# A change to a kernel

A Trainium2 kernel in Tile for eight cores. Each change is traced through the code before it is run; then its result is given, and at the end why.

## The inputs

From the reference program:

~~~python
kernel_name = 'mk_cond_seq_d2_seqx_r4_732997'
~~~

The reference program's inputs, by name, type and shape, before any split over the cores:

~~~text
x: bfloat16 [32, 256, 256]
cond_2048: bfloat16 [32, 512]
mask_BxSx1_fk1: bfloat16 [32, 256, 1]
mask_BxS_ff1: bfloat16 [32, 256]
L0_cond_ln_w: bfloat16 [256]
L0_cond_ln_b: bfloat16 [256]
L0_cond_Wq: bfloat16 [256, 256]
L0_cond_bq: bfloat16 [256]
L0_cond_Wk: bfloat16 [256, 256]
L0_cond_bk: bfloat16 [256]
L0_cond_Wv: bfloat16 [256, 256]
L0_cond_bv: bfloat16 [256]
L0_cond_W_emb: bfloat16 [512, 512]
L0_cond_b_emb: bfloat16 [512]
L0_cond_ln2_w: bfloat16 [256]
L0_cond_ln2_b: bfloat16 [256]
L0_cond_W_out: bfloat16 [256, 256]
L0_cond_b_out: bfloat16 [256]
L1_cond_norm_w: bfloat16 [256]
L1_cond_norm_b: bfloat16 [256]
L1_cond_q_w: bfloat16 [256, 256]
L1_cond_q_b: bfloat16 [256]
L1_cond_k_w: bfloat16 [256, 256]
L1_cond_k_b: bfloat16 [256]
L1_cond_v_w: bfloat16 [256, 256]
L1_cond_v_b: bfloat16 [256]
L1_cond_emb_w: bfloat16 [512, 512]
L1_cond_emb_b: bfloat16 [512]
L1_cond_sb_norm_w: bfloat16 [256]
L1_cond_sb_norm_b: bfloat16 [256]
L1_cond_out_w: bfloat16 [256, 256]
L1_cond_out_b: bfloat16 [256]
~~~

## The kernel

This version passes the check below. Parts that the changes do not touch are left out, as marked.

~~~python
import concourse.tile as tile
from concourse import mybir
from concourse.libnrt import PhysicalAddress, get_dma_mask_from_physical, logical_to_physical_core_id
from concourse.masks import make_identity
BF = mybir.dt.bfloat16
F32 = mybir.dt.float32
AF = mybir.ActivationFunctionType
ALU = mybir.AluOpType
SHARD = ("core_a", "core_b", "hbm")
EPS = 1e-5
NB = 4
L0, L1 = "L0_cond_", "L1_cond_"
SPLIT = (0,)
FILL = (0, 0, 0, 2)
LIMIT = 128 * 8 * NB * 50
OFFSETS = (0.0, 9.0, 16.0, 24.0)
PULL = 0.003
CHOICE = {}
NUDGE = {}
def input_shard_spec():
    return {
        "x": (SHARD, None, None),
        "cond_2048": (SHARD, None),
        "mask_BxSx1_fk1": (SHARD, None, None),
        "mask_BxS_ff1": (SHARD, None),
    }
class Plan:
    HOP = {"PE": 0.2, "DVE": 0.16, "ACT": 0.15, "Pool": 0.1, "SP": 0.65, "DMA": 1.5, "NET": 1.3}
    OWN = {"PE": 0.0, "DVE": 0.13, "ACT": 0.15, "Pool": 0.06, "SP": 0.0, "DMA": 0.0, "NET": 0.0}
    TICK, PHASE, WARM_COLUMNS = 3.41333, 8.66, 3060
    def __init__(self, slots):
        self.ops = []
        self.slots = dict(slots)
        self.pool_of = {}
        self.parts = {}
        self.where = {}
    def rotating(self, name, pool):
        self.pool_of[name] = (pool, "y", "s") if pool == "m" else (pool,)
    def op(self, eng, cost, fn, r=(), w=(), b=0, lag=None, base=0.0, alt=(), cols=None, warm=None, drain=0.0):
        i = len(self.ops)
        deps = set()
        for t in r:
            for wr, rd in self._touching(t):
                deps.update(wr)
        for t in w:
            for wr, rd in self._touching(t):
                deps.update(wr)
                deps.update(rd)
        for t in w:
            n, p = self._split(t)
            parts = self.parts.setdefault(n, {})
            if p is None:
                parts.clear()
            parts[p] = ([i], [])
        for t in r:
            n, p = self._split(t)
            self.parts.setdefault(n, {}).setdefault(p, ([], []))[1].append(i)
        bufs = {t[0] if isinstance(t, tuple) else t for t in (*r, *w)}
        self.ops.append(dict(eng=eng, cost=cost, fn=fn, alts=[(eng, cost, fn), *alt], deps=deps - {i}, bufs=[x for x in bufs if x in self.pool_of], cols=cost * 1200 if cols is None else cols, still=cols is not None and cols < 200, warm=warm or cost * 0.61, drain=drain, w=tuple(w), b=b, lag=lag, base=base))
        return i
    @staticmethod
    def _split(t):
        return t if isinstance(t, tuple) else (t, None)
    def _touching(self, t):
        n, p = self._split(t)
        return [v for k, v in self.parts.get(n, {}).items() if p is None or k is None or k == p]
    def lag(self, i, j):
        a = self.ops[i]
        if a["lag"] is not None:
            return a["lag"]
        return self.OWN[a["eng"]] if a["eng"] == self.ops[j]["eng"] else self.HOP[a["eng"]]
    def on_array(self, o, t, columns):
        tick = int((t + self.PHASE) / self.TICK)
        if o["still"]:
            columns[tick] = columns.get(tick, 0.0) + o["cols"]
            return t + o["cost"]
        left = 1.0
        while True:
            cost = o["cost"]
            if columns.get(tick - 1, 0.0) >= self.WARM_COLUMNS:
                cost = o["warm"] * (1.0 if columns.get(tick - 2, 0.0) >= self.WARM_COLUMNS else 0.82)
            edge = (tick + 1) * self.TICK - self.PHASE
            if t + left * cost <= edge:
                columns[tick] = columns.get(tick, 0.0) + left * o["cols"]
                return t + left * cost
            part = (edge - t) / cost
            columns[tick] = columns.get(tick, 0.0) + part * o["cols"]
            left -= part
            t = edge
            tick += 1
    def schedule(self, offsets, pull=0.0, choice=None, nudge=None):
        ops = self.ops
        n = len(ops)
        succ = [[] for _ in range(n)]
        for j, o in enumerate(ops):
            o["eng"], o["cost"], o["fn"] = o["alts"][0]
            for i in o["deps"]:
                succ[i].append(j)
        tail = [0.0] * n
        for i in range(n - 1, -1, -1):
            tail[i] = ops[i]["cost"] + max([self.lag(i, j) + tail[j] for j in succ[i] if ops[j]["b"] == ops[i]["b"]], default=0.0)
        nudge = nudge or {}
        choice = choice or {}
        key = [offsets[o["b"]] - tail[i] + o["base"] + nudge.get(i, 0.0) for i, o in enumerate(ops)]
        columns = {}
        left = [len(o["deps"]) for o in ops]
        preds = [sorted(o["deps"]) for o in ops]
        reader = {}
        gaps = {"DVE": [], "ACT": [], "Pool": []}
        scores = False
        touches, holds, free_at = {}, {}, {p: [0.0] * k for p, k in self.slots.items()}
        for o in ops:
            for x in o["bufs"]:
                touches[x] = touches.get(x, 0) + 1
        clock = {e: 0.0 for e in self.HOP}
        pending = [i for i in range(n) if not left[i]]
        order, self.end = [], {}
        def slot(x):
            best = None
            for q in self.pool_of[x]:
                m = min(free_at[q], default=float("inf"))
                if best is None or m < best[0]:
                    best = (m, q)
                if scores:
                    break
            return best
        def place(i, e, cost):
            t = 0.0
            for p in preds[i]:
                o = ops[p]
                lag = o["lag"] if o["lag"] is not None else self.OWN[e] if o["eng"] == e else self.HOP[o["eng"]]
                t = max(t, self.end[p] + lag)
            for x in ops[i]["bufs"]:
                if x not in holds:
                    t = max(t, slot(x)[0])
                elif e != "PE" and x in reader and reader[x][0] != e:
                    t = max(t, reader[x][1])
            for g0, g1 in gaps.get(e, ()):
                u = max(g0, t)
                if u + cost <= g1:
                    return u
            return max(clock[e], t)
        while pending:
            best = None
            for i in pending:
                k = choice.get(i, 0)
                e, cost, _ = ops[i]["alts"][k]
                t = place(i, e, cost)
                v = (t + pull * key[i], key[i], i, k, t)
                if best is None or v < best:
                    best = v
            _, _, i, k, t = best
            assert t < float("inf"), "no order fits the buffers"
            o = ops[i]
            o["eng"], o["cost"], o["fn"] = e, _, _ = o["alts"][k]
            for x in o["bufs"]:
                if x not in holds:
                    m, q = slot(x)
                    free_at[q].remove(m)
# ... lines 160 to 187 left out
    def emit(self):
        for i in self.schedule(OFFSETS, PULL, CHOICE, NUDGE):
            self.ops[i]["fn"]()
def kernel(tc, ins, outs):
# ... lines 192 to 199 left out
    ):
        every = [cp.tile([128, 8, 512], BF, name=f"every{b}") for b in range(NB - 1)]
        every.append([cp.tile([128, 8, 256], BF, name=f"every{NB - 1}_{t}") for t in range(2)])
        redo = [cp.tile([128, 8, 512], BF, name=f"redo{b}") for b in range(NB)]
        flags = cp.tile([128, 8, 2], F32, name="flags")
# ... lines 205 to 210 left out
def build(nc, tc, cc, ins, out, every, redo, flags, cp, pools):
    V, G, A, T, S = nc.vector, nc.gpsimd, nc.scalar, nc.tensor, nc.sync
    pid_sp = S.partition_id()
    P = Plan(dict(e=8, s=2, y=1, m=3))
    tiles = {}
    stage = [0]
    def sb(name, shape, dt=BF):
        if name not in tiles:
            tiles[name] = cp.tile(shape, dt, name=name)
        return tiles[name]
    def rot(name, pool, shape, dt):
        P.rotating(name, pool)
        key = (stage[0], name)
        def get():
            if key not in tiles:
                q = P.where.get(name, pool)
                tiles[key] = pools[q].tile(shape, dt, name="r_" + q, tag=q)
            return tiles[key]
        return get
    rank = [0]
    lanes = []
    def load(eng, dst, src, w, us=0.02, cost=0.38):
        rank[0] += 1
        e = {"SP": S, "ACT": A, "Pool": G}[eng]
        w = w if isinstance(w, list) else [w]
        r = []
        if eng != "Pool":
            r = [f"lane{lanes[-8]}"] if len(lanes) >= 8 else []
            lanes.append(rank[0])
        cost = {"SP": cost, "ACT": 0.72, "Pool": cost + 0.12}[eng]
        lag = (4.2 if eng == "Pool" else 2.13) + us - cost
        P.op(eng, cost, lambda: e.dma_start(out=dst, in_=src), r=r, w=[*w, f"lane{rank[0]}"], lag=lag, base=-20000.0 + 100.0 * rank[0])
    xs = sb("xs", [128, NB, 2, 256])
    x = [xs[:, b] for b in range(NB)]
    recips = sb("recips", [128, NB, 50], F32)
    vA, vB, vC = sb("vA", [6, 128]), sb("vB", [24, 128]), sb("vC", [14, 128])
    w = [sb(f"w{l}", [128, 2, 768]) for l in range(2)]
    wo = [sb(f"wo{l}", [128, 2, 256]) for l in range(2)]
    we = [sb(f"we{l}", [128, 4, 512]) for l in range(2)]
    rw = [sb(f"rw{l}", [128, 256]) for l in range(2)]
    rf, wf = sb("rf", [128, 256]), sb("wf", [128, 2, 768])
    orow = sb("orow", [128, 2, 256])
    ob = sb("ob", [128, 256])
    xr = [sb(f"xr_{b}", [128, 2, 256], F32) for b in range(NB)]
    ones2 = sb("ones", [128, 256])
    ones = ones2[:, 0:128]
    ident = sb("ident", [128, 128])
    bmask, bm = sb("bmask", [128, 128]), sb("bm", [128, 2, 128])
    mk = [sb(f"mk{l}", [128, NB, 2]) for l in range(2)]
    mhalf = sb("mhalf", [128, 2], F32)
    warm = sb("warm", [128, 1], F32)
    zero = sb("zero", [128, 1], F32)
    eo = sb("eo", [128, 2], F32)
    def load_x(a, e):
        load("SP", xs[:, a:e], ins["x"][a:e].rearrange("b (p j) d -> p b j d", j=2), [f"x{b}" for b in range(a, e)], 0.4 * (e - a))
    def load_rows(t, name, r0, src, eng, n=2):
        load(eng, t[r0:r0 + n, :], ins[src][:].rearrange("(c p) -> c p", p=128), (name, r0))
    def load_w(l, i, src, eng="SP"):
        load(eng, w[l][:, :, i * 256:(i + 1) * 256], ins[src][:].rearrange("(c p) n -> p c n", p=128), (f"w{l}", i), 0.38, 0.72)
    def load_k(t, name, src, eng="SP"):
        load(eng, t[:], ins[src].rearrange("(c p) n -> p c n", p=128), name, 0.38 if t.shape[1] == 2 else 1.56, 0.72)
    def load_row(l, src, eng):
        load(eng, rw[l][0:1, :], ins[src][:].unsqueeze(0), f"rw{l}")
    def load_bias(t, name, src, eng):
        load(eng, t[0:1], ins[src][:].unsqueeze(0).unsqueeze(1).to_broadcast([1, 2, 256]), name)
    P.op("DVE", 0.05, lambda: V.memset(warm[:], 0.0), w=["warm"], base=-1000)
    P.op("Pool", 1.48, lambda: None, w=["entry"], base=-30000)
    P.op("Pool", 0.05, lambda: G.memset(zero[:], 0.0), w=["zero"], base=-1000)
    P.op("Pool", 0.5, lambda: make_identity(nc, ident[:]), w=["ident"], base=-1001)
    P.op("DVE", 0.05, lambda: V.memset(mhalf[:], -0.5), w=["mhalf"], base=-1000)
    for l in range(2):
        P.op("DVE", 0.14, lambda l=l: V.memset(rw[l][:], 0.0), w=[f"rw{l}"], base=-990 + l)
    P.op("DVE", 0.14, lambda: V.memset(rf[:], 0.0), w=["rf"], base=-980)
    P.op("DVE", 0.28, lambda: V.memset(orow[:], 0.0), w=["orow0"], base=-990)
    def mk_ones():
        V.memset(ones2[:], 0.0)
        V.memset(ones2[0:1, :], 1.0)
    P.op("DVE", 0.53, mk_ones, w=["ones"], base=-900)
    def mk_bmask():
        V.memset(bmask[:], 0.0)
        for h in range(4):
            V.memset(bmask[32 * h:32 * h + 32, 32 * h:32 * h + 32], 1.0)
    P.op("DVE", 0.35, mk_bmask, w=["bmask"], base=-900)
    load_x(0, 1)
    load_rows(vA, "vA", 0, L0 + "ln_w", "ACT")
    load("Pool", vB[8:24, :], ins["cond_2048"][:].rearrange("b (k p) -> (b k) p", p=128), ("vB", 8))
    load_w(0, 1, L0 + "Wk")
    load_rows(vA, "vA", 2, L0 + "ln_b", "ACT")
    load("Pool", mk[0][:], ins["mask_BxSx1_fk1"].rearrange("b (p j) o -> p b (j o)", j=2), "mk0", 0.2, 0.64)
    load_x(1, NB)
    load_rows(vA, "vA", 4, L0 + "bq", "ACT")
    load_rows(vB, "vB", 0, L0 + "ln2_w", "Pool")
    load_w(0, 2, L0 + "Wv")
    load_w(0, 0, L0 + "Wq")
    load_row(0, L0 + "bv", "ACT")
    P.op("ACT", 1.45, lambda: A.activation(warm[:], warm[:], AF.Exp), r=["warm"], w=["warm"], base=-20000 + 100 * rank[0] + 50)
    load_rows(vB, "vB", 2, L0 + "ln2_b", "SP")
    load_rows(vB, "vB", 4, L0 + "b_emb", "SP", 4)
    load_k(we[0], "we0", L0 + "W_emb")
    load_k(wo[0], "wo0", L0 + "W_out")
    load_bias(orow, "orow0", L0 + "b_out", "SP")
    load_rows(vC, "vC", 0, L1 + "norm_w", "SP")
    load_rows(vC, "vC", 2, L1 + "norm_b", "SP")
    load_rows(vC, "vC", 12, L1 + "q_b", "SP")
    load_w(1, 0, L1 + "q_w")
    load_w(1, 1, L1 + "k_w")
    load_rows(vC, "vC", 4, L1 + "sb_norm_w", "SP")
    load_rows(vC, "vC", 6, L1 + "sb_norm_b", "SP")
    load_rows(vC, "vC", 8, L1 + "emb_b", "SP", 4)
    load_w(1, 2, L1 + "v_w")
    load("SP", mk[1][:], ins["mask_BxS_ff1"].rearrange("b (p j) -> p b j", j=2), "mk1", 0.02)
    load_row(1, L1 + "v_b", "SP")
    load_k(we[1], "we1", L1 + "emb_w")
    load_k(wo[1], "wo1", L1 + "out_w")
    load("SP", ob[:], ins[L1 + "out_b"][:].unsqueeze(0).to_broadcast([128, 256]), "ob")
    vx0 = [sb(f"vx0_{b}", [128, 2, 2, 130]) for b in range(NB)]
    vx1 = [sb(f"vx1_{b}", [128, 2, 16, 17]) for b in range(NB)]
    attx = [sb(f"attx{b}", [128, 2, 132]) for b in range(NB)]
    em = [sb(f"em{l}", [128, NB, 2], F32) for l in range(2)]
    mm = [sb(f"mm{l}", [128, NB, 2], F32) for l in range(2)]
    for l in range(2):
        mt = sb(f"mt{l}", [128, NB, 2], F32)
        P.op("Pool", 0.16, lambda l=l, mt=mt: G.tensor_scalar(mt[:], mk[l][:], 1e6, -1e6, op0=ALU.mult, op1=ALU.add), r=[f"mk{l}"], w=[f"mt{l}"])
        P.op("ACT", 0.1, lambda l=l, mt=mt: A.activation(em[l][:], mt[:], AF.Exp), r=[f"mt{l}"], w=[f"em{l}"])
        P.op("Pool", 0.16, lambda l=l: G.tensor_tensor(mm[l][:], em[l][:], mk[l][:], op=ALU.mult), r=[f"em{l}", f"mk{l}"], w=[f"mm{l}"])
    for b in range(NB):
        P.op("Pool", 0.13, lambda b=b: G.tensor_copy(vx0[b][:, :, :, 128:129].rearrange("p t g o -> p t (g o)"), em[0][:, b, :].unsqueeze(2).to_broadcast([128, 2, 2])),
             r=["em0"], w=[(f"vx0_{b}", "m")], b=b)
        P.op("Pool", 0.15, lambda b=b: G.tensor_copy(vx1[b][:, :, :, 16:17].rearrange("p t h o -> p t (h o)"), em[1][:, b, :].unsqueeze(2).to_broadcast([128, 2, 16])),
             r=["em1"], w=[(f"vx1_{b}", "m")], b=b)
    def mk_eo():
        idv = ident[:].rearrange("p (a e i) -> p e a i", e=2, i=16)
        for e in range(2):
            V.tensor_reduce(eo[:, e:e + 1], idv[:, e], axis=mybir.AxisListType.XY, op=ALU.add)
    P.op("DVE", 0.27, mk_eo, r=["ident"], w=["eo"])
    def to_cols(vt, name, n):
        c = sb("cols_" + name, [128, n], F32)
        pt = rot("pt_" + name, "m", [128, 64], BF)
        P.op("PE", 0.11, lambda: T.transpose(pt()[:, 0:n], vt[0:n, :], ident[0:n, 0:n]), r=[name, "ident"], w=["pt_" + name], cols=n)
        P.op("DVE", 0.08, lambda: V.tensor_copy(c[:], pt()[:, 0:n]), r=["pt_" + name], w=["cols_" + name])
        return c
    cA, cB, cC = to_cols(vA, "vA", 6), to_cols(vB, "vB", 24), to_cols(vC, "vC", 14)
    lnw, lnb = (cA[:, 0:2], cC[:, 0:2]), (cA[:, 2:4], cC[:, 2:4])
    lnc = ("cols_vA", "cols_vC")
    ebq = sb("ebq", [128, 2], F32)
    P.op("ACT", 0.1, lambda: A.activation(ebq[:], cA[:, 4:6], AF.Exp), r=["cols_vA"], w=["ebq"])
    for g in range(2):
        P.op("DVE", 0.165, lambda g=g: V.tensor_scalar(bm[:, g], bmask[:], ebq[:, g:g + 1], None, op0=ALU.mult), r=["bmask", "ebq"], w=[("bm", g)],
             alt=[("Pool", 0.4, lambda g=g: G.tensor_scalar(bm[:, g], bmask[:], ebq[:, g:g + 1], zero[:], op0=ALU.mult, op1=ALU.add))])
    def indicator(b):
        for g in range(2):
            G.tensor_copy(attx[b][:, g, 128:132], bm[:, g, 0:128:32])
    for b in range(NB):
        P.op("Pool", 0.26, lambda b=b: indicator(b), r=["bm"], w=[(f"attx{b}", "i")], b=b)
    lnbh = sb("lnbh", [128, 2])
    P.op("DVE", 0.07, lambda: V.tensor_copy(lnbh[:], lnb[1]), r=[lnc[1]], w=["lnbh"])
    for i in range(3):
        def on_dve(i=i):
            for c in range(2):
                V.tensor_scalar(wf[:, c, i * 256:i * 256 + 256], w[1][:, c, i * 256:i * 256 + 256], lnw[1][:, c:c + 1], None, op0=ALU.mult)
        def on_pool(i=i):
            for c in range(2):
                G.tensor_scalar(wf[:, c, i * 256:i * 256 + 256], w[1][:, c, i * 256:i * 256 + 256], lnw[1][:, c:c + 1], zero[:], op0=ALU.mult, op1=ALU.add)
        P.op("Pool", 1.06, on_pool, r=[("w1", i), lnc[1], "zero"], w=[("wf", i)], alt=[("DVE", 0.4, on_dve)])
    pr = rot("pr", "m", [128, 2, 256], F32)
    bq1 = sb("bq1", [128, 2], F32)
    def shift():
        for c in range(2):
            T.matmul(pr()[0:1, 0], lnbh[:, c:c + 1], w[1][:, c, 512:768], start=(c == 0), stop=(c == 1))
        for d in range(2):
            for c in range(2):
                T.matmul(pr()[:, 1, d:d + 1], w[1][:, c, d * 128:d * 128 + 128], lnbh[:, c:c + 1], start=(c == 0), stop=(c == 1))
    P.op("PE", 0.53, shift, r=["lnbh", ("w1", 0), ("w1", 2)], w=["pr"], cols=516)
    P.op("DVE", 0.335, lambda: V.tensor_tensor(rf[0:1, :], pr()[0:1, 0], rw[1][0:1, :], op=ALU.add), r=["pr", "rw1", "rf"], w=["rf"])
    P.op("DVE", 0.07, lambda: V.tensor_tensor(bq1[:], pr()[:, 1, 0:2], cC[:, 12:14], op=ALU.add), r=["pr", "cols_vC"], w=["bq1"])
    us, thc, scT = sb("us", [128, 16], F32), sb("thc", [128, 16], F32), sb("scT", [128, 16])
    P.op("DVE", 0.08, lambda: V.tensor_scalar(us[:], cB[:, 8:24], 0.5, None, op0=ALU.mult), r=["cols_vB"], w=["us"])
    P.op("ACT", 0.11, lambda: A.activation(thc[:], us[:], AF.Tanh), r=["us"], w=["thc"])
    P.op("DVE", 0.09, lambda: V.scalar_tensor_tensor(scT[:], thc[:], 1.0, us[:], op0=ALU.add, op1=ALU.mult), r=["us", "thc"], w=["scT"])
    emb = {}
    for l, (lw, lb, eb, dep) in enumerate(((cB[:, 0:2], cB[:, 2:4], cB[:, 4:8], "cols_vB"), (cC[:, 4:6], cC[:, 6:8], cC[:, 8:12], "cols_vC"))):
        pe = rot(f"pe{l}", "m", [128, 4, NB], F32)
        def mm_e(l=l, pe=pe):
            for m in range(4):
                for k in range(4):
                    T.matmul(pe()[:, m], we[l][:, k, m * 128:m * 128 + 128], scT[:, k:16:4], start=(k == 0), stop=(k == 3))
        P.op("PE", 0.38, mm_e, r=["scT", f"we{l}"], w=[f"pe{l}"], cols=64)
        es = sb(f"es{l}", [128, 4, NB], F32)
        P.op("DVE", 0.1, lambda l=l, pe=pe, es=es, eb=eb: V.tensor_tensor(es[:], pe()[:], eb.unsqueeze(2).to_broadcast([128, 4, NB]), op=ALU.add),
             r=[f"pe{l}", dep], w=[f"es{l}"])
        hw = sb(f"hw{l}", [128, 4], F32)
        tb = sb(f"tb{l}", [128, 2, NB], F32)
        Am, Bm = sb(f"Am{l}", [128, 2, NB], F32), sb(f"Bm{l}", [128, 2, NB], F32)
        cols = [128, 2, NB]
        def halves(hw=hw, lw=lw, lb=lb):
            G.tensor_scalar(hw[:, 0:2], lw, 0.5, 0.0, op0=ALU.mult, op1=ALU.add)
            G.tensor_scalar(hw[:, 2:4], lb, 0.5, 0.0, op0=ALU.mult, op1=ALU.add)
        P.op("Pool", 0.3, halves, r=[dep], w=[f"hw{l}"])
        P.op("DVE", 0.09, lambda hw=hw, tb=tb, es=es: V.scalar_tensor_tensor(tb[:], es[:, 0:2], 1.0, hw[:, 2:4].unsqueeze(2).to_broadcast(cols), op0=ALU.add, op1=ALU.mult),
             r=[f"es{l}", f"hw{l}"], w=[f"tb{l}"])
        P.op("DVE", 0.09, lambda hw=hw, Am=Am, es=es: V.scalar_tensor_tensor(Am[:], es[:, 0:2], 1.0, hw[:, 0:2].unsqueeze(2).to_broadcast(cols), op0=ALU.add, op1=ALU.mult),
             r=[f"es{l}", f"hw{l}"], w=[(f"AB{l}", 0)])
        P.op("DVE", 0.09, lambda Bm=Bm, tb=tb, es=es: V.scalar_tensor_tensor(Bm[:], es[:, 2:4], 0.5, tb[:], op0=ALU.mult, op1=ALU.add),
             r=[f"es{l}", f"tb{l}"], w=[(f"AB{l}", 1)])
        emb[l] = (Am, Bm)
    BOTH = (0, 1)
    HALVES = [(0,), (1,)]
    def rng(ts):
        return ts[0], ts[-1] + 1
    def layernorm(src, sname, tag, b, ts):
        st, mv = sb(f"st_{tag}", [128, 2, 6], F32), sb(f"mv_{tag}", [128, 2, 2], F32)
        ve, rs, ng = sb(f"ve_{tag}", [128, 2], F32), sb(f"rs_{tag}", [128, 2], F32), sb(f"ng_{tag}", [128, 2], F32)
        z = sb(f"z_{b}", [128, 2, 256])
        st2 = sb("st2", [128, 2, 6], F32)
        a, e = rng(ts)
        k = ts[0]
        for t in ts:
            if (tag, t) == (f"n1_{NB - 1}_1", 1) and stage[0] == 0:
                for q in range(2):
                    P.op("DVE", 0.2, lambda t=t, q=q: V.bn_stats(st2[:, q], src[:, t, q * 128:q * 128 + 128]), r=[(sname, (t, 2 * q))], w=[(f"st_{tag}", (t, q))], b=b)
                P.op("DVE", 0.08, lambda t=t: V.bn_aggr(mv[:, t], st2[:]), r=[(f"st_{tag}", (t, q)) for q in range(2)], w=[(f"mv_{tag}", t)], b=b)
                continue
            P.op("DVE", 0.335, lambda t=t: V.bn_stats(st[:, t], src[:, t]), r=[(sname, t)], w=[(f"st_{tag}", t)], b=b)
            P.op("DVE", 0.075, lambda t=t: V.bn_aggr(mv[:, t], st[:, t]), r=[(f"st_{tag}", t)], w=[(f"mv_{tag}", t)], b=b)
        P.op("DVE", 0.07, lambda: V.tensor_scalar(ve[:, a:e], mv[:, a:e, 1], EPS, None, op0=ALU.add),
             r=[(f"mv_{tag}", t) for t in ts], w=[(f"ve_{tag}", k)], b=b,
             alt=[("Pool", 0.16, lambda: G.tensor_scalar(ve[:, a:e], mv[:, a:e, 1], EPS, 0.0, op0=ALU.add, op1=ALU.add))])
        P.op("Pool", 0.35 + 0.16 * len(ts), lambda: G.tensor_tensor(rs[:, a:e], ve[:, a:e], mhalf[:, a:e], op=ALU.pow), r=[(f"ve_{tag}", k), "mhalf"], w=[(f"rs_{tag}", k)], b=b)
        for t in ts:
            def on_pool(t=t):
                G.tensor_scalar(ng[:, t:t + 1], mv[:, t, 0:1], -1.0, 0.0, op0=ALU.mult, op1=ALU.add)
                G.tensor_scalar(z[:, t], src[:, t], ng[:, t:t + 1], rs[:, t:t + 1], op0=ALU.add, op1=ALU.mult)
            def on_dve(t=t):
                V.tensor_scalar(z[:, t], src[:, t], mv[:, t, 0:1], rs[:, t:t + 1], op0=ALU.subtract, op1=ALU.mult)
            P.op("DVE", 0.256, on_dve, r=[(f"rs_{tag}", k), (f"mv_{tag}", t)] + ([(sname, t)] if (tag, stage[0]) != (f"n1_{NB - 1}_1", 0) else [(sname, (t, 0)), (sname, (t, 2))]), w=[(f"z_{b}", t)], b=b, alt=[("Pool", 0.7, on_pool)])
        return z, f"z_{b}"
    def flip(z, zname, tag, b, ts):
        pz = rot(f"pz_{tag}{ts[0]}", "m", [128, 2, 256], BF)
        def f():
            for t in ts:
                for c in range(2):
                    T.transpose(pz()[:, c, t * 128:t * 128 + 128], z[:, t, c * 128:c * 128 + 128], ident[:])
        P.op("PE", 0.215 * len(ts), f, r=[(zname, t) for t in ts] + ["ident"], w=[f"pz_{tag}{ts[0]}"], b=b)
        return pz, f"pz_{tag}{ts[0]}"
    def affine(src, sname, dst, dname, sc, bi, deps, b, ts):
        a, e = ts[0] * 128, ts[-1] * 128 + 128
        for c in range(2):
            P.op("DVE", 0.13 + (e - a) * 0.00075, lambda c=c: V.tensor_scalar(dst[:, c, a:e], src()[:, c, a:e], sc(c), bi(c), op0=ALU.mult, op1=ALU.add),
                 r=[sname, *deps], w=[(dname, (c, ts[0]))], b=b,
                 alt=[("ACT", 0.24 + (e - a) * 0.00083, lambda c=c: A.activation(dst[:, c, a:e], src()[:, c, a:e], AF.Identity, scale=sc(c), bias=bi(c)))])
        return [(dname, (c, ts[0])) for c in range(2)]
    def modulate_project(y, yname, l, b, resid, rname, dst, dname, ts, chunked=False):
        tag = f"n{l}_{b}_{ts[0]}"
        z, zn = layernorm(y, yname, tag, b, ts)
        pz, pn = flip(z, zn, tag, b, ts)
        Am, Bm = emb[l]
        a, e = ts[0] * 128, ts[-1] * 128 + 128
        m0, m1 = rng(ts)
        u, th, g = sb(f"u_{b}", [128, 2, 256]), sb(f"th_{b}", [128, 2, 256]), sb(f"g_{b}", [128, 2, 256])
        po = rot(f"po{l}_{b}_{ts[0]}", "m", [128, 2, 256], F32)
        pon = f"po{l}_{b}_{ts[0]}"
        if chunked:
            un = affine(pz, pn, u, f"u_{b}", lambda c: Am[:, c, b:b + 1], lambda c: Bm[:, c, b:b + 1], [f"AB{l}"], b, ts)
            for c in range(2):
                P.op("ACT", 0.095 + (e - a) / 1200, lambda c=c: A.activation(th[:, c, a:e], u[:, c, a:e], AF.Tanh), r=[un[c]], w=[(f"th_{b}", (ts[0], c))], b=b)
            for c in range(2):
                P.op("DVE", 0.068 + (e - a) / 960, lambda c=c: V.scalar_tensor_tensor(g[:, c, a:e], th[:, c, a:e], 1.0, u[:, c, a:e], op0=ALU.add, op1=ALU.mult),
                     r=[un[c], (f"th_{b}", (ts[0], c))], w=[(f"g_{b}", (ts[0], c))], b=b)
                def f(c=c):
                    if l == 0 and c == 0:
                        T.matmul(po()[:, m0:m1].rearrange("p t n -> p (t n)"), ones, orow[:, m0:m1].rearrange("p t n -> p (t n)"), start=True, stop=False)
                    for t in ts:
                        T.matmul(po()[:, t], g[:, c, t * 128:t * 128 + 128], wo[l][:, c], start=(l == 1 and c == 0), stop=(c == 1 and (l == 1 or t == ts[-1])))
                P.op("PE", (0.43 if l == 0 and c == 0 else 0.215) * len(ts), f, r=[(f"g_{b}", (ts[0], c)), f"wo{l}"] + (["orow0", "ones"] if l == 0 and c == 0 else []), w=[pon], b=b)
        else:
            un = affine(pz, pn, u, f"u_{b}", lambda c: Am[:, c, b:b + 1], lambda c: Bm[:, c, b:b + 1], [f"AB{l}"], b, ts)
            P.op("ACT", 0.1 + 2 * (e - a) / 1200, lambda: A.activation(th[:, :, a:e], u[:, :, a:e], AF.Tanh), r=un, w=[(f"th_{b}", ts[0])], b=b)
            def on_pool():
                G.tensor_scalar(g[:, :, a:e], th[:, :, a:e], 1.0, 0.0, op0=ALU.add, op1=ALU.add)
                G.tensor_tensor(g[:, :, a:e], g[:, :, a:e], u[:, :, a:e], op=ALU.mult)
            P.op("DVE", 0.068 + 2 * (e - a) / 960, lambda: V.scalar_tensor_tensor(g[:, :, a:e], th[:, :, a:e], 1.0, u[:, :, a:e], op0=ALU.add, op1=ALU.mult),
                 r=[*un, (f"th_{b}", ts[0])], w=[(f"g_{b}", ts[0])], b=b,
                 alt=[("Pool", 1.15 * len(ts), on_pool)])
            def f():
                if l == 0:
                    T.matmul(po()[:, m0:m1].rearrange("p t n -> p (t n)"), ones, orow[:, m0:m1].rearrange("p t n -> p (t n)"), start=True, stop=False)
                for t in ts:
                    for c in range(2):
                        T.matmul(po()[:, t], g[:, c, t * 128:t * 128 + 128], wo[l][:, c], start=(l == 1 and c == 0), stop=(c == 1 and (l == 1 or t == ts[-1])))
            P.op("PE", (0.64 if l == 0 else 0.43) * len(ts), f, r=[(f"g_{b}", ts[0]), f"wo{l}"] + (["orow0", "ones"] if l == 0 else []), w=[pon], b=b)
        P.op("DVE", 0.068 + len(ts) * 0.267, lambda: V.tensor_tensor(dst(m0, m1), po()[:, m0:m1], resid[:, m0:m1], op=ALU.add),
             r=[pon] + [(rname, t) for t in ts], w=[(dname, t) for t in ts], b=b)
    def project_T(pname, l, i, xT, xn, b):
        p = rot(pname, "m", [128, 2, 256], F32)
        wt, wn, _, _ = source(l, i)
        for dc in range(2):
            for ts in sorted({k[1] for _, k in xn}):
                whole = not any(k[1] for _, k in xn)
                a, e = (0, 256) if whole else (ts * 128, ts * 128 + 128)
                def f(dc=dc, a=a, e=e):
                    for c in range(2):
                        T.matmul(p()[:, dc, a:e], wt[:, c, i * 256 + dc * 128:i * 256 + dc * 128 + 128], xT[:, c, a:e], start=(c == 0), stop=(c == 1))
                P.op("PE", 0.43 if whole else 0.22, f, r=[n for n in xn if n[1][1] == ts] + [wn], w=[(pname, (dc, ts))], b=b)
        return p
    def source(l, i):
        return (wf, ("wf", i), rf, "rf") if l else (w[0], ("w0", i), rw[0], "rw0")
    def project(pname, l, i, xT, xn, b, bias=False):
        p = rot(pname, "m", [128, 2, 256], F32)
        wt, wn, rt, rn = source(l, i)
        def f():
            for t in range(2):
                if bias:
                    T.matmul(p()[:, t], ones, rt[:], start=True, stop=False)
                for c in range(2):
                    T.matmul(p()[:, t], xT[:, c, t * 128:t * 128 + 128], wt[:, c, i * 256:i * 256 + 256], start=(c == 0 and not bias), stop=(c == 1))
        P.op("PE", 1.28 if bias else 0.86, f, r=[*xn, wn] + [rn, "ones"] * bias, w=[pname], b=b)
        return p
# ... lines 528 to 538 left out
            P.op("DVE", 0.068 + (e - a) * 0.00103, lambda pz=pz, a=a, e=e: V.tensor_copy(xT[:, :, a:e], pz()[:, :, a:e]),
                 r=[pn], w=[(f"xT_{b}", (0, ts[0]))], b=b,
                 alt=[("ACT", 0.06 + (e - a) * 0.00167, lambda pz=pz, a=a, e=e: A.copy(xT[:, :, a:e], pz()[:, :, a:e]))])
            names.append((f"xT_{b}", (0, ts[0])))
        return xT, names
    def masked_v(pv, pn, vx, vname, mmul, b, h, l):
        def on_act():
            for t in range(2):
                A.activation(vx[:, t], pv()[:, t].rearrange("p (h l) -> p h l", h=h), AF.Copy, scale=mmul[:, b, t:t + 1])
        P.op("DVE", 0.61, lambda: V.tensor_tensor(vx, pv()[:].rearrange("p t (h l) -> p t h l", h=h),
                                                mmul[:, b].unsqueeze(2).unsqueeze(3).to_broadcast([128, 2, h, 256 // h]), op=ALU.mult),
             r=[pn, f"mm{l}"], w=[(vname, "v")], b=b, alt=[("ACT", 0.72, on_act)])
    def layer0(b, groups):
        xT, xn = normed_T(x[b], f"x{b}", 0, b, groups)
        ek, eq = sb(f"ek{b}", [128, 2, 256]), sb(f"eq{b}", [128, 2, 256])
        pk = project(f"pk0_{b}", 0, 1, xT, xn, b)
        P.op("ACT", 0.478, lambda: A.activation(ek[:], pk()[:], AF.Exp), r=[f"pk0_{b}"], w=[f"ek{b}"], b=b)
        pv = project(f"pv0_{b}", 0, 2, xT, xn, b, True)
        masked_v(pv, f"pv0_{b}", vx0[b][:, :, :, 0:128], f"vx0_{b}", mm[0], b, 2, 0)
        pq = project_T(f"pq0_{b}", 0, 0, xT, xn, b)
        P.op("ACT", 0.478, lambda: A.activation(eq[:], pq()[:], AF.Exp), r=[f"pq0_{b}"], w=[f"eq{b}"], b=b)
        layer0_mix(b, bm)
        for ts in groups:
            modulate_project(tiles[f"y_{b}"], f"y_{b}", 0, b, x[b], f"x{b}", lambda m0, m1: x1[b][:, m0:m1], f"x1_{b}", ts, b in SPLIT)
    def layer0_mix(b, mask):
        ek, eq = tiles[f"ek{b}"], tiles[f"eq{b}"]
        pa = rot(f"pa{b}", "m", [128, 2, 130], F32)
        def f():
            for g in range(2):
                for t in range(2):
                    T.matmul(pa()[:, g, 0:129], ek[:, t, g * 128:g * 128 + 128], vx0[b][:, t, g, 0:129], start=(t == 0), stop=(t == 1))
# ... lines 570 to 572 left out
        for g in range(2):
            P.op("DVE", 0.263, lambda g=g: V.scalar_tensor_tensor(attx[b][:, g, 0:128], pa()[:, g, 0:128], rk[:, g, 0:1], mask[:, g], op0=ALU.mult, op1=ALU.mult),
                 r=[f"pa{b}", "bm", ("recips", f"k{b}")], w=[(f"attx{b}", g)], b=b)
        y = sb(f"y_{b}", [128, 2, 256])
        for t in range(2):
            py = rot(f"py0_{b}_{t}", "m", [128, 2, 132], F32)
            def f(t=t, py=py):
                for g in range(2):
                    T.matmul(py()[:, g], eq[:, g, t * 128:t * 128 + 128], attx[b][:, g, :], start=True, stop=True)
# ... lines 582 to 584 left out
            P.op("DVE", 0.335, lambda t=t, py=py, rq=rq: V.tensor_tensor(
                y[:, t].rearrange("p (g h l) -> p g h l", g=2, h=4),
                py()[:, :, 0:128].rearrange("p g (h l) -> p g h l", h=4),
                rq.unsqueeze(3).to_broadcast([128, 2, 4, 32]), op=ALU.mult), r=[f"py0_{b}_{t}", ("recips", f"q{b}{t}")], w=[(f"y_{b}", t)], b=b)
    def layer1_pre(b, groups):
        xT, xn = normed_T(x1[b], f"x1_{b}", 1, b, groups)
        layer1_qkv(b, xT, xn, mm[1])
    def layer1_qkv(b, xT, xn, vmask):
# ... lines 593 to 598 left out
        for d in range(2):
            P.op("DVE", 0.335, lambda d=d: V.tensor_scalar(q0[:, d], pq()[:, d], bq1[:, d:d + 1], None, op0=ALU.add), r=[(f"pq1_{b}", (d, t)) for t in BOTH] + ["bq1"], w=[(f"q0{b}", d)], b=b,
                 alt=[("ACT", 0.45, lambda d=d: A.activation(q0[:, d], pq()[:, d], AF.Identity, bias=bq1[:, d:d + 1]))])
        for e in range(2):
            P.op("DVE", 0.263, lambda e=e: V.tensor_scalar(q[:, :, e], q0[:], eo[:, e:e + 1], None, op0=ALU.mult), r=[f"q0{b}", "eo"], w=[(f"q{b}", e)], b=b,
                 alt=[("Pool", 1.0, lambda e=e: G.tensor_scalar(q[:, :, e], q0[:], eo[:, e:e + 1], zero[:], op0=ALU.mult, op1=ALU.add))])
        pv = project(f"pv1_{b}", 1, 2, xT, xn, b, True)
        masked_v(pv, f"pv1_{b}", vx1[b][:, :, :, 0:16], f"vx1_{b}", vmask, b, 16, 1)
    ys = [sb(f"y_{b}", [128, 2, 256]) for b in range(NB)]
    kTs = [sb(f"kT{b}", [128, 2, 256]) for b in range(NB)]
    def attention(b):
        kT, q = tiles[f"kT{b}"], tiles[f"q{b}"]
        for n in range(2):
# ... lines 612 to 618 left out
                def f(s=s, j=j, n=n, dc=dc):
                    for _ in range(FILL[b]):
                        T.matmul(s()[:, 0, 0], ident[:], kT[:, dc, :], start=True, stop=True)
                    for t in range(2):
                        for r in range(2):
                            r0 = ((j % 2) * 2 + r) * 32
                            T.matmul(s()[:, r, t], kT[r0:r0 + 32, dc, t * 128:t * 128 + 128],
                                     q[r0:r0 + 32, dc, :, n * 128:n * 128 + 128], start=True, stop=True)
# ... lines 627 to 630 left out
                def f(py=py, e=e, j=j):
                    for r in range(2):
                        for o in range(2):
                            h = 4 * j + 2 * r + o
                            for t in range(2):
                                T.matmul(py()[:, h], e()[:, r, t, o], vx1[b][:, t, h, :], start=(t == 0), stop=(t == 1))
                P.op("PE", 0.2, f, r=[en, (f"vx1_{b}", "v"), (f"vx1_{b}", "m")], w=[(pyn, j), "order_av"], b=b, cols=136)
            halves = [(0, 4)] if (b, n) != (NB - 1, 1) else [(0, 2), (2, 4)]
            for j0, j1 in halves:
# ... lines 640 to 644 left out
                P.op("DVE", 0.07 + (h1 - h0) * 0.0167, lambda py=py, rq=rq, n=n, h0=h0, h1=h1: V.tensor_tensor(
                    ys[b][:, n, 16 * h0:16 * h1].rearrange("p (h l) -> p h l", l=16), py()[:, h0:h1, 0:16], rq.to_broadcast([128, h1 - h0, 16]), op=ALU.mult),
                    r=[*pj, ("recips", f"s{b}{n}{h0}")], w=[(f"y_{b}", part)], b=b)
    def keep_clock(b, after, us):
        sn = f"fill{b}"
        s = rot(sn, "s", [128, 2, 2, 256], F32)
        def f():
            for _ in range(us):
                T.matmul(s()[:, 0].rearrange("p t n -> p (t n)"), ident[:], kTs[b][:].rearrange("p c n -> p (c n)"), start=True, stop=True)
        P.op("PE", 0.4267 * us, f, r=[after], w=[sn], b=b)
    def result(b):
        def dst(m0, m1):
            if m1 - m0 == 1:
                return xo[b][m0].unsqueeze(1)
            return every[b][:, 0].rearrange("p (j d) -> p j d", j=2)
        return dst
    def post(b, ts):
        modulate_project(ys[b], f"y_{b}", 1, b, xr[b], f"xr_{b}", result(b), f"xo_{b}", ts, b == NB - 1)
# ... lines 663 to 676 left out
    def send_piece(b, name, dst, src, sem, to, us):
        P.op("Pool", 0.3, lambda: gather(dst, src, sem), r=[(f"xo_{b}", name) if name is not None else f"xo_{b}"], w=[(f"sent{b}", name)], b=b, lag=0.4)
        P.op("NET", us / 5, lambda: None, r=[(f"sent{b}", name)], w=[(f"every{b}", name)], b=b)
        def store():
            with tc.If(pid_sp == 0):
                S.dma_start(out=to, in_=dst[:])
        P.op("SP", 0.7, store, r=[(f"every{b}", name)], w=[(f"store{b}", name)], b=b)
        P.op("DMA", us, lambda: None, r=[(f"store{b}", name)], w=[(f"out{b}", name)], b=b)
    def send(b):
        send_piece(b, None, every[b], every[b][:, 0], cc.sems[b],
                   out.rearrange("(r b) (p j) d -> b p r (j d)", b=NB, j=2)[b], 2.91)
    def send_half(b, t):
        send_piece(b, t, every[b][t], every[b][t][:, 0], cc.sems[b + t],
                   out.rearrange("(r b) (p j) d -> b j p r d", b=NB, j=2)[b, t], 1.46)
# ... lines 691 to 709 left out
    def check(a, e, c):
        V.tensor_scalar(okay[:, a:e], every_r[:, a:e], 1e-30, None, op0=ALU.is_gt)
        V.scalar_tensor_tensor(okay[:, a:e], every_r[:, a:e], 1e30, okay[:, a:e], op0=ALU.is_lt, op1=ALU.mult, accum_out=mine[:, c:c + 1])
    late = [("recips", f"s{NB - 1}1{h}") for h in (0, 8)]
    early = [("recips", f"k{b}") for b in range(NB)] + [("recips", f"q{b}{t}") for b in range(NB) for t in BOTH]
# ... lines 715 to 717 left out
    def share():
        inc = cc.remote_dma_broadcast_einops(flags[:], mine[:], remote_sem=cc.sems[NB + 1], repeat="R p f -> S p R f")
        cc.wait_inc(cc.sems[NB + 1], inc, acquire=[flags[:]])
# ... lines 721 to 723 left out
    def count():
        with nc.allow_low_precision("whole numbers below 2**24"):
            V.tensor_reduce(total[:], pf()[:], axis=mybir.AxisListType.X, op=ALU.add)
    P.op("DVE", 0.1, count, r=["pf"], w=["total"], b=NB - 1)
    fast = P
    def shifted():
        nonlocal P
        stage[0] = 1
        P = Plan(dict(e=8, s=2, y=1, m=3))
# ... lines 733 to 737 left out
        def mask_rows(l, b):
            diag, rows, add = sb("diag", [128, 2, 128], F32), sb(f"mrows{l}", [128, 256], F32), sb("madd", [128, 2], F32)
            V.tensor_scalar(add[:], mk32[l][:, b], 1e6, -1e6, op0=ALU.mult, op1=ALU.add)
            for t in range(2):
                V.tensor_scalar(diag[:, t], id32[:], add[:, t:t + 1], None, op0=ALU.mult)
            pm = pools["m"].tile([128, 256], F32, name="pm", tag="m")
            T.matmul(pm[:], ones32[:], diag[:].rearrange("p t n -> p (t n)"), start=True, stop=True)
            V.tensor_copy(rows[:], pm[:])
            return rows
        def flip4(src, dst):
            pt = pools["m"].tile([128, 2, 256], BF, name="pt4", tag="m")
            for t in range(2):
                for c in range(2):
                    T.transpose(pt[:, c, t * 128:t * 128 + 128], src[:, t, c * 128:c * 128 + 128], ident[:])
            V.tensor_copy(dst[:], pt[:])
        def run():
            nonlocal P
            for o in P.ops:
                o["fn"]()
            stage[0] += 1
            P = Plan(dict(e=8, s=2, y=1, m=3))
        for g in range(2):
            V.tensor_copy(bm[:, g], bmask[:])
        for b in range(NB):
            indicator(b)
# ... lines 763 to 767 left out
        for b in range(NB):
# ... lines 769 to 786 left out
            flip4(tmp, tiles[f"eq{b}"])
            layer0_mix(b, bm)
            modulate_project(tiles[f"y_{b}"], f"y_{b}", 0, b, x[b], f"x{b}", lambda m0, m1: x1[b][:, m0:m1], f"x1_{b}", BOTH)
            xT, xn = normed_T(x1[b], f"x1_{b}", 1, b, [BOTH])
# ... lines 791 to 795 left out
            for n in range(2):
                py = pools["y"].tile([128, 16, 17], F32, name="pys", tag="y")
                for h in range(16):
                    dc, r0, o = h // 8, (h % 8) // 2 * 32, h % 2
                    ps = pools["m"].tile([128, 256], F32, name="pss", tag="m")
                    T.matmul(ps[:], q[r0:r0 + 32, dc, o, n * 128:n * 128 + 128], kT[r0:r0 + 32, dc, :], start=True, stop=True)
                    V.tensor_tensor(sh[:, 0], ps[:], rows[:], op=ALU.add)
                    V.tensor_reduce(mx[:, 0, 0:1], sh[:, 0], axis=mybir.AxisListType.X, op=ALU.max)
                    V.tensor_scalar(sh[:, 0], sh[:, 0], mx[:, 0, 0:1], None, op0=ALU.subtract)
                    A.activation(tmp[:, 0], sh[:, 0], AF.Exp)
                    pt = pools["m"].tile([128, 2, 128], BF, name="pte", tag="m")
# ... lines 807 to 812 left out
                V.reciprocal(rq[:], py[:, :, 16:17])
                V.tensor_tensor(ys[b][:, n].rearrange("p (h l) -> p h l", h=16), py[:, :, 0:16], rq[:].to_broadcast([128, 16, 16]), op=ALU.mult)
            modulate_project(ys[b], f"y_{b}", 1, b, xr[b], f"xr_{b}", lambda m0, m1: redo[b][:, 0].rearrange("p (j d) -> p j d", j=2), f"xo_{b}", BOTH)
            run()
# ... lines 817 to 821 left out
    def guarded():
        good = nc.values_load(total[0:1, 0:1], min_val=0, max_val=128 * 8 * NB * 50, skip_runtime_bounds_check_because="a count of flags")
        with tc.If(good < LIMIT, preferred_fallthrough_block=False):
            shifted()
    return fast, guarded
~~~

## The check

Each version is built for the chip and then run in the instruction-level simulator with its race detector on. The run must end, and the outputs must be finite and agree with the reference within bounds. A version can fail by a data race, a semaphore race, a deadlock, NaN or inf, wrong values, a read of memory that it has not written, or a refusal by the build. The simulator fills memory that was never written with NaN and refuses most reads of bytes that still belong to an earlier tile. Tile gives a tile its slot at its first write; tiles of one tag take their slots in the order in which the code first writes them, while other ready work may be reordered; a deadlock over slots is found when the kernel is built.

## Change 1, to the kernel above

~~~diff
--- before.py
+++ after.py
@@ -13,10 +13,10 @@
 SPLIT = (0,)
 FILL = (0, 0, 0, 2)
 LIMIT = 128 * 8 * NB * 50
-OFFSETS = (0.0, 9.0, 16.0, 24.0)
-PULL = 0.003
-CHOICE = {}
-NUDGE = {}
+OFFSETS = (0.0, 188.2, 684.8, 1109.6)
+PULL = 0.0
+CHOICE = {65: 1, 74: 1, 95: 1, 97: 1, 103: 1, 107: 1, 108: 1, 112: 1, 134: 1, 145: 1, 147: 1, 149: 1, 150: 1, 160: 1, 162: 1, 164: 1, 167: 1, 171: 1, 183: 1, 188: 1, 221: 1, 240: 1, 243: 1, 245: 1, 246: 1, 250: 1, 268: 1, 270: 1, 273: 1, 274: 1, 283: 1, 286: 1, 293: 1, 334: 1, 336: 1, 358: 1, 359: 1, 363: 1, 381: 1, 384: 1, 386: 1, 387: 1, 398: 1, 399: 1, 406: 1, 412: 1, 466: 1, 468: 1, 472: 1, 476: 1, 494: 1, 497: 1, 502: 1, 509: 1, 512: 1, 524: 1, 525: 1, 561: 1, 563: 1, 565: 1}
+NUDGE = {43: -1406.8, 44: -605.3, 45: -1100.9, 46: 768.5, 47: 639.6, 48: 805.5, 49: -1161.7, 50: 768.2, 51: -1268.2, 52: 211.1, 53: -1818.6, 54: -405.7, 55: -301.4, 56: -833.3, 57: -1121.1, 58: -1056.2, 59: -676.6, 60: 404.9, 61: -834.3, 62: -1191.3, 63: -1053.0, 64: -506.8, 65: -1036.5, 66: -1121.6, 67: -1138.1, 68: -1346.6, 69: -1765.4, 70: -2099.2, 71: -1086.6, 72: 338.7, 73: 590.5, 74: -886.0, 75: 940.1, 76: -991.1, 77: -672.7, 78: -784.7, 79: -618.0, 80: -575.3, 81: 403.4, 82: -1052.9, 83: -1414.7, 84: -527.9, 85: -655.8, 86: -528.1, 87: -1129.8, 88: -551.9, 89: 799.8, 90: -535.8, 91: -1004.7, 92: -541.9, 93: -1116.8, 94: -779.3, 95: -1364.2, 96: -1154.8, 97: -1061.5, 98: -1363.3, 99: -825.9, 100: -772.1, 101: -1106.9, 102: -1107.2, 103: -1465.3, 104: -1061.5, 105: -1034.8, 106: -1466.3, 107: -532.4, 108: -603.7, 109: 598.1, 110: -463.7, 111: -1404.1, 112: -818.9, 113: 406.5, 114: -1471.2, 115: 486.9, 116: -1333.6, 117: -465.2, 118: 597.9, 119: -682.9, 120: -1046.3, 121: -1046.7, 122: -1111.5, 123: -905.0, 124: -820.5, 125: -1177.7, 126: -677.3, 127: -975.3, 128: -926.9, 129: -927.2, 130: -915.3, 131: 535.0, 132: -988.0, 133: 1122.7, 134: -981.7, 135: -900.7, 136: -982.9, 137: 717.6, 138: -1068.7, 139: 1115.2, 140: -574.2, 141: 1043.4, 142: -985.4, 143: -975.6, 144: -821.2, 145: 540.3, 146: 537.3, 147: 279.2, 148: 1061.4, 149: 718.2, 150: -506.7, 151: -982.7, 152: 715.3, 153: 481.5, 154: 1078.0, 155: -984.4, 156: 1072.2, 157: -446.4, 158: 484.9, 159: -521.8, 160: 786.8, 161: -1369.2, 162: 767.6, 163: -1983.8, 164: 1097.8, 165: -528.8, 166: 518.5, 167: 745.2, 168: 735.2, 169: 465.7, 170: -2156.1, 171: 1151.8, 172: 843.1, 173: -1416.8, 174: -1896.6, 175: -1896.2, 176: -1995.6, 177: -2088.1, 178: 1175.9, 179: -2117.2, 180: -2184.0, 181: -1996.0, 182: -2117.4, 183: 1247.3, 184: 945.1, 185: 956.7, 186: 960.3, 187: -1896.8, 188: 432.3, 189: -1894.7, 190: 946.8, 191: -1871.7, 192: -1872.1, 193: 432.2, 194: -1699.4, 195: -1902.2, 196: 432.2, 197: -1749.6, 198: -1865.0, 199: 432.0, 200: -1767.8, 201: -437.9, 202: -631.6, 203: -1764.7, 204: 360.4, 205: -1768.2, 206: -1768.3, 207: 315.0, 208: -1359.5, 209: -1701.8, 210: 358.1, 211: -1704.3, 212: -1702.5, 213: 496.8, 214: -1301.1, 215: -294.7, 216: -376.7, 217: -578.1, 218: -470.2, 219: -340.5, 220: -334.9, 221: 1720.6, 222: 1655.1, 223: -475.4, 224: -475.6, 225: 1227.9, 226: -335.9, 227: -365.1, 228: 1073.7, 229: -218.2, 230: 1230.8, 231: -399.4, 232: -373.6, 233: 353.8, 234: 771.2, 235: -572.3, 236: -898.9, 237: -1013.9, 238: -965.4, 239: -832.5, 240: -1208.7, 241: -1341.3, 242: -761.1, 243: -1342.0, 244: -1559.6, 245: -671.0, 246: -646.8, 247: 293.5, 248: -618.2, 249: 699.1, 250: -750.1, 251: 770.6, 252: 744.4, 253: 465.7, 254: 702.3, 255: -957.3, 256: -1097.7, 257: -1164.2, 258: 909.0, 259: -1355.6, 260: -1296.8, 261: 927.3, 262: -1157.1, 263: -1103.4, 264: 234.8, 265: -1171.7, 266: -1176.9, 267: -1240.4, 268: -1583.4, 269: -1583.4, 270: 674.9, 271: 302.9, 272: 862.2, 273: -1344.2, 274: 526.0, 275: -1258.4, 276: 304.8, 277: -2180.0, 278: 709.9, 279: 296.9, 280: 397.7, 281: 271.0, 282: 768.3, 283: 686.6, 284: 820.5, 285: 538.7, 286: 611.6, 287: -2098.8, 288: 620.7, 289: 699.4, 290: 609.8, 291: -1928.1, 292: -2057.4, 293: 538.4, 294: -1951.1, 295: -1954.1, 296: -819.4, 297: -810.8, 298: -498.0, 299: 595.4, 300: -2063.1, 301: 940.3, 302: -1625.2, 303: 139.1, 304: 876.5, 305: -1754.2, 306: 274.5, 307: 1041.4, 308: -1525.4, 309: 142.2, 310: 1002.4, 311: -1758.7, 312: 313.7, 313: 1042.6, 314: -511.7, 315: -546.7, 316: -1557.6, 317: 313.3, 318: 1045.0, 319: 878.2, 320: 897.3, 321: 1038.9, 322: 1015.4, 323: 893.3, 324: 1044.4, 325: 1042.2, 326: 897.1, 327: 916.0, 328: -657.7, 329: -640.1, 330: -640.8, 331: -559.4, 332: -559.1, 333: -581.8, 334: -569.8, 335: -526.8, 336: -549.7, 337: -549.5, 338: 1547.0, 339: -563.1, 340: -850.5, 341: 785.7, 342: -575.3, 343: 347.0, 344: -620.9, 345: 370.5, 346: 180.2, 347: -1.9, 348: 1258.1, 349: -1354.1, 350: -1506.9, 351: -1349.5, 352: -1425.2, 353: -1349.6, 354: -1704.2, 355: -1339.3, 356: -1717.6, 357: -2055.8, 358: -1136.4, 359: -1638.3, 360: 281.6, 361: 99.9, 362: 389.5, 363: -1183.3, 364: 448.5, 365: 212.1, 366: -1658.5, 367: 436.0, 368: -1579.0, 369: 52.7, 370: -47.5, 371: 242.3, 372: -1036.9, 373: -197.1, 374: 403.2, 375: 378.9, 376: -186.0, 377: -1090.4, 378: 386.5, 379: -1090.6, 380: -209.0, 381: 109.7, 382: -1916.2, 383: -211.2, 384: 303.5, 385: -2789.0, 386: 75.8, 387: 476.1, 388: 481.4, 389: -94.0, 390: -2613.3, 391: 29.6, 392: -1081.7, 393: 412.8, 394: 105.7, 395: 53.2, 396: -1111.1, 397: -1032.2, 398: -908.0, 399: -1018.2, 400: -2374.3, 401: -1239.1, 402: -1089.0, 403: -986.8, 404: 547.3, 405: 548.6, 406: -963.0, 407: -2375.6, 408: -2378.6, 409: -1140.0, 410: -976.6, 411: -1019.3, 412: 846.5, 413: -2033.2, 414: -1025.2, 415: 555.6, 416: 419.2, 417: 569.7, 418: 642.3, 419: 417.5, 420: 952.8, 421: 554.7, 422: 419.0, 423: 354.7, 424: 518.8, 425: 268.4, 426: 565.5, 427: -1047.6, 428: -1019.5, 429: 536.8, 430: 308.3, 431: 360.0, 432: 661.5, 433: 305.4, 434: 587.3, 435: 491.4, 436: 273.8, 437: 590.8, 438: 953.6, 439: 304.8, 440: 353.9, 441: -1067.6, 442: -166.7, 443: -1044.6, 444: -159.4, 445: -1342.9, 446: -1351.0, 447: -988.9, 448: 239.5, 449: -1055.6, 450: -1303.0, 451: 438.7, 452: -1061.9, 453: -1056.8, 454: 443.6, 455: -1048.6, 456: 355.8, 457: -1050.2, 458: -121.9, 459: -1129.8, 460: 1025.7, 461: 1316.6, 462: -1820.5, 463: -1721.8, 464: -1516.5, 465: -1669.0, 466: -2156.5, 467: -296.9, 468: -504.3, 469: -1682.9, 470: 2.8, 471: -2170.6, 472: -2018.5, 473: -32.5, 474: -385.7, 475: -177.6, 476: -366.5, 477: -176.1, 478: -33.3, 479: -2095.0, 480: -184.5, 481: 56.1, 482: -566.9, 483: -292.0, 484: -3211.8, 485: -168.0, 486: -39.8, 487: -2953.6, 488: -513.2, 489: -391.9, 490: -36.6, 491: 44.4, 492: -367.3, 493: -285.8, 494: -1393.9, 495: -1410.2, 496: -317.3, 497: -1285.4, 498: -2665.8, 499: -318.0, 500: -1624.0, 501: -654.0, 502: -1235.5, 503: -2859.7, 504: -1603.8, 505: -1349.8, 506: -1432.2, 507: -1445.8, 508: -1402.5, 509: 478.9, 510: 539.8, 511: -1347.1, 512: 565.6, 513: 130.0, 514: -1510.0, 515: 399.0, 516: 398.5, 517: 130.3, 518: 143.1, 519: -114.2, 520: 141.0, 521: 143.2, 522: -1558.1, 523: -1482.3, 524: -1372.9, 525: -1450.7, 526: 243.8, 527: -1503.8, 528: 574.3, 529: -190.7, 530: -59.4, 531: 573.5, 532: 199.6, 533: 622.2, 534: 23.8, 535: -133.3, 536: 476.3, 537: -288.4, 538: 280.6, 539: -438.2, 540: -473.6, 541: -178.4, 542: -12.5, 543: 43.6, 544: -111.9, 545: -490.6, 546: 19.5, 547: -31.2, 548: 14.7, 549: 25.6, 550: -65.4, 551: 29.7, 552: 151.4, 553: -246.2, 554: -613.1, 555: -1473.5, 556: -185.8, 557: -140.7, 558: -47.8, 559: -78.7, 560: -121.0, 561: -546.3, 562: -648.6, 563: -675.2, 564: -8.0, 565: -362.3, 566: -243.7, 567: -480.8, 568: -446.1, 569: -139.1, 570: -470.8, 571: 0.9, 572: -263.6, 573: 149.2, 574: -223.4, 575: -1412.2, 576: 747.4, 577: 434.0, 578: -78.9, 579: -120.5, 580: -103.6, 581: 90.5, 582: -508.9, 583: -80.5, 584: -386.0, 585: -170.3, 586: -27.1, 587: -362.9, 588: -464.0, 589: -75.9, 590: -348.4, 591: -24.5, 592: -388.1, 593: -81.1, 594: -260.3, 595: -1332.2, 596: 736.7, 597: 422.4, 598: -1784.8, 599: -189.5, 600: -117.7, 601: -515.3, 602: -265.5, 603: 15.8}
 def input_shard_spec():
     return {
         "x": (SHARD, None, None),
~~~

### Trace

1. The diff has one hunk with four constants.
 - `OFFSETS` goes from `(0.0, 9.0, 16.0, 24.0)` to `(0.0, 188.2, 684.8, 1109.6)`. It feeds `key` in `schedule`.
 - `PULL` goes from 0.003 to 0.0. It feeds `v = (t + pull * key[i], key[i], i, k, t)`.
 - `CHOICE` goes from empty to about sixty entries `i: 1`. Each picks `ops[i]["alts"][1]`, so it changes an engine and a closure.
 - `NUDGE` goes from empty to entries for ops 43 to 603, added to `key`.
 - No shape, tag, pool size or semaphore is edited. What changes is the emission order, the engine of some ops, and the pool given to each rotating "m" name.

2. Can a new order break data flow? `emit` runs `for i in self.schedule(...)`, calling `fn`. An op joins `pending` only through `left`, the count of its `deps`; the initial line is `pending = [i for i in range(n) if not left[i]]`. The update of `left` is in the omitted part of `schedule`. `deps` holds writers for each read, and writers and readers for each write, so it covers RAW, WAW and WAR by name. Keys only rank members of `pending`. With `pull` 0 the rank is `(t, key, i)`. Any such order is topological over the recorded names, and Tile derives semaphores from the real accesses in that order.

3. Are there real dependencies missing from the names, which a new order could expose? Writes into shared tiles are the place to look.
 - `z_{b}`: layer 0 and layer 1 use the same name, so `flip` reads and later writes are tied by (`z_b`, t).
 - `u_{b}`: parts are (c, ts[0]) in both layers. For b=0 split in layer 0 the part (c,1) is written; a layer 1 whole write would carry (c,0) and not match (c,1). The layer-1 write needs x1_0, which needs po from g from u, so the old readers precede it by data.
 - `th_{b}`, `g_{b}`: the parts differ between chunked and whole forms, and the same chain holds: layer 1 of b follows layer 0 of b through x1.
 - `st2` is used only for one tag and one t.
 - `ones`, `zero`, `mhalf`: the affines of `modulate_project` on ACT use scale and bias from `Am`, `Bm`, with `AB{l}` in r.
 
4. `zero[:]` is read by the Pool alternates of `bm` and of `q`, whose r lists are `["bmask", "ebq"]` and `[f"q0{b}", "eo"]`, without "zero". Could a Pool alternate be emitted before the memset of `zero`? That op has base -1000 and no deps, so it is ready at t near the Pool entry op (1.48). It is op-indexed among the first few and not nudged, since `NUDGE` starts at 43. `bm` waits for `ebq`, which waits for a load of `vA` (lag about 2.13), a transpose and an Exp. With rank by earliest t, the memset is placed at about 1.5 to 2 µs, before any `bm` at several µs. The Pool loads have base near -20000 and compete at the same t, but there are three, two of 0.5 and `mk0` of 0.76; `mk0` and `vB` total about 1.76 µs. Loads with lower key go first at equal t: entry 1.48, three loads to about 3, identity at 0.5, then zero with key near -1000. `to_cols` needs `ident`, so the identity's end precedes the transposes. The memset of `zero` is ready together with the identity, and it precedes `bm`, which lies PE, DVE and ACT hops after the identity. It closes.

5. Are the alternates legal? Index 1 exists only for ops with `alt`; a wrong index would raise IndexError at `ops[i]["alts"][k]`. The numbering must match the op list. Later entries cannot be fully counted because `normed_T`, `layer1_qkv` and `attention` have omitted lines. Counting the head: warm, entry, zero, ident, mhalf give 0–4; rw 5–6; rf 7; orow 8; ones 9; bmask 10; then loads. Load ops up to `ob` number 34 with the Exp: 11 to 44 or near it. Then six mask ops, eight copies, eo, six to_cols ops and ebq reach about 65–66.

6. The count made exact: loads before Exp are x, vA, vB, Wk, vA, mk0, x, vA, vB, Wv, Wq, bv, twelve, 11–22; Exp 23; after it vB, vB, we0, wo0, bias, vC, vC, vC, q, k, vC, vC, vC, v, mk1, row, we1, wo1, ob, nineteen, 24–42. `NUDGE` starting at 43 fits exactly. Mask ops 43–48, copies 49–56, eo 57, to_cols 58–63, ebq 64, bm 65 and 66. `65: 1` is the first `bm`, which has an alternate. Indicators 67–70, lnbh 71, wf 72–74; `74: 1` is the third `wf` on DVE. The table belongs to this op list.

7. The alternates by engine. Pool ones: `bm`, `ve`, `z`, `g`, `q` work on SBUF tiles only. ACT ones read PSUM: affine, xT copy, masked_v, q0. `on_pool` for `z` writes `ng` itself. No Pool alternate reads PSUM.

8. Slots: `assert t < float("inf")` guards an unfit order while scheduling, and `place` gives an op that needs a new slot a finite time only when `free_at` holds one. Rotating tiles get slots in emission order, and their last use is emitted before reuse. With PE in order, could a slot waiter block its own releaser? The releaser of an old tile is emitted before the new tile's first write, so waits point backwards. The commit lines are omitted.

9. Sends: Pool gathers across b use `cc.sems[b]`, or `cc.sems[b + t]` for a batch sent in halves, separate per batch. Order among them may change, but equally on all cores, as the schedule is deterministic. Waits in `gather` are omitted.

10. The riskiest access is `zero` read without its name, closed by the identity chain in step 4. The table aligns with the op list, and order respects `deps`. The forecast is a pass, with the omitted commit lines the remaining risk.

Verdict before the run: it passes the check (chance of passing: 88 in 100).

### Result

The version read memory that it had not written, or went out of bounds.

~~~text
concourse.bass_interp.WorkerFailure: Worker process crashed during simulation: 1 (exit code 1), 2 (exit code 1), 3 (exit code 1), 4 (exit code 1), 5 (exit code 1), 6 (exit code 1), 7 (exit code 1), 8 (exit code 1)
Worker 1 raised RuntimeError: Attempt to read data for sbuf tensor zero_153 (id: 45) accessed memory that's uninitialized
(The other workers' errors are in this exception's `raised`, and on stderr.)
~~~

## Trying a fix

All eight workers crashed; worker 1's line says `zero_153`, the tile `zero`, was read unwritten. Step 4 saw that the Pool alternates of `bm` and `q` read `zero[:]` without naming it, but took an early memset for certain. Entry, three Pool loads and the identity fill Pool to about 3.74. The memset then has key -1000 minus its tail, while `NUDGE` lets other Pool work, likely layernorm's `pow`, go first at equal t. By about 4.64 `ebq` can be ready, and op 65, nudged by -1036.5 and put on Pool by `65: 1`, can outrank the memset. Tile cannot wait for a memset emitted later. The repair is to supply a recorded edge, which holds in every table, as an earlier base would not. The `q` alternates have the same omission; `wf` already names `zero`.

~~~diff
--- before.py
+++ after.py
@@ -356,5 +356,5 @@
     P.op("ACT", 0.1, lambda: A.activation(ebq[:], cA[:, 4:6], AF.Exp), r=["cols_vA"], w=["ebq"])
     for g in range(2):
-        P.op("DVE", 0.165, lambda g=g: V.tensor_scalar(bm[:, g], bmask[:], ebq[:, g:g + 1], None, op0=ALU.mult), r=["bmask", "ebq"], w=[("bm", g)],
+        P.op("DVE", 0.165, lambda g=g: V.tensor_scalar(bm[:, g], bmask[:], ebq[:, g:g + 1], None, op0=ALU.mult), r=["bmask", "ebq", "zero"], w=[("bm", g)],
              alt=[("Pool", 0.4, lambda g=g: G.tensor_scalar(bm[:, g], bmask[:], ebq[:, g:g + 1], zero[:], op0=ALU.mult, op1=ALU.add))])
     def indicator(b):
@@ -601,5 +601,5 @@
                  alt=[("ACT", 0.45, lambda d=d: A.activation(q0[:, d], pq()[:, d], AF.Identity, bias=bq1[:, d:d + 1]))])
         for e in range(2):
-            P.op("DVE", 0.263, lambda e=e: V.tensor_scalar(q[:, :, e], q0[:], eo[:, e:e + 1], None, op0=ALU.mult), r=[f"q0{b}", "eo"], w=[(f"q{b}", e)], b=b,
+            P.op("DVE", 0.263, lambda e=e: V.tensor_scalar(q[:, :, e], q0[:], eo[:, e:e + 1], None, op0=ALU.mult), r=[f"q0{b}", "eo", "zero"], w=[(f"q{b}", e)], b=b,
                  alt=[("Pool", 1.0, lambda e=e: G.tensor_scalar(q[:, :, e], q0[:], eo[:, e:e + 1], zero[:], op0=ALU.mult, op1=ALU.add))])
         pv = project(f"pv1_{b}", 1, 2, xT, xn, b, True)
~~~

Every printed reader of `zero` now depends on op 2, so no key can emit one before the memset. No op is added, so the indices of `CHOICE` and `NUDGE` still fit, and no space is taken. The new edges can change tails of `zero` and so the greedy order, which could meet the slot assertion or expose another unnamed read hidden behind this crash. The printed lines show none that lacks a data path to its writer, so a pass is likely. Chance of passing: 83 in 100.

The patched version passed the check.

The run confirms that the two edges suffice; it shows neither which reader crashed nor the estimated times, which, like the `pow` guess, rest partly on left-out commit lines. It was not run on a chip. The patch cures the fault and keeps all four constants. The `q` edge is probably redundant, since layer 1 projections read `wf`. The edges also bind the DVE forms, which never read `zero`.

## Why change 1 failed

The rule comes from the code: `op` builds `deps` solely from the names in r and w, and `emit` calls the closures in the order that `schedule` returns. In the earlier passing kernel `CHOICE` was empty, so `bm` ran on DVE with `None` as second scalar and never read `zero`.

A chip would be exposed (not run): Pool would add stale SBUF bytes into `bm`, the layer 0 mask.

The trace in hindsight. Step 4 found the right missing name and then closed it wrongly. "The memset of `zero` is ready together with the identity, and it precedes `bm`" assumes that readiness fixes emission. The identity chain orders `bm` after `ident`; it contains no edge to the memset. Its estimate of "about 1.5 to 2 µs" for the memset is false too: by the printed costs, the entry op and the three Pool loads, all with lower keys, fill Pool to 1.48 + 0.5 + 0.76 + 0.5 = 3.24.

The closure rested on estimated microseconds, although the commit part of `schedule` is left out and step 6 showed that op 65 really takes the Pool alternate. An early ready time does not stop other ready Pool work with lower keys from going first.

Step 2 holds as written, since it limits `deps` to recorded names; the gap was an access with no recorded name. Step 10 repeated step 4's false closure when it called the read of `zero` "closed by the identity chain".

The `q` alternate that step 4 listed beside `bm` is safer: `wf` declares `"zero"` in every form, and layer 1 projections read `wf` through `source`, though the `pq1` call itself is left out. The patched version gives both an edge, so its pass does not tell them apart; this path is what points to `bm`. The op count in step 6 is right, and it corrects step 5, whose 34 loads with the Exp are 32 (ops 11 to 42).

To carry over. When a change switches ops to alternate closures or reorders them, compare every buffer each chosen closure reads or writes with the op's declared reads and writes, and close a missing name only by a dependency path, not by estimated times.
